# A change to a kernel

A Trainium2 kernel in raw Bass. Each change is traced through the code before it is run; then its result is given, and at the end why.

## The inputs

From the reference program:

~~~python
kernel_name = 'mk_vit_tower_postln_d2_tok_img256_r4_fbe535'
~~~

The reference program's inputs, by name, type and shape:

~~~text
x: float32 [4, 64, 56, 56]
L0_tok_W1: float32 [576, 64]
L0_tok_b1: float32 [64]
L0_tok_W2: float32 [64, 576]
L0_tok_b2: float32 [576]
L0_tok_W3: float32 [576, 64]
L0_tok_b3: float32 [64]
L0_attn_norm1_g: float32 [64]
L0_attn_norm1_b: float32 [64]
L0_attn_conv_w: float32 [64, 1, 3]
L0_attn_conv_b: float32 [64]
L0_attn_in_proj_w: float32 [256, 64]
L0_attn_ssm_conv_w: float32 [128, 1, 4]
L0_attn_ssm_conv_b: float32 [128]
L0_attn_x_proj_w: float32 [68, 128]
L0_attn_dt_proj_w: float32 [128, 4]
L0_attn_dt_proj_b: float32 [128]
L0_attn_A_log: float32 [128, 32]
L0_attn_Dp: float32 [128]
L0_attn_out_proj_w: float32 [64, 128]
L0_attn_norm2_g: float32 [64]
L0_attn_norm2_b: float32 [64]
L0_attn_mlp_w1: float32 [256, 64]
L0_attn_mlp_b1: float32 [256]
L0_attn_mlp_w2: float32 [64, 256]
L0_attn_mlp_b2: float32 [64]
L0_ffn_W1: float32 [64, 256]
L0_ffn_b1: float32 [256]
L0_ffn_Wg: float32 [256, 8]
L0_ffn_bg: float32 [8]
L0_ffn_Wd: float32 [8, 256, 64]
L0_ffn_bd: float32 [8, 64]
L1_attn_W_qkv: float32 [64, 192]
L1_attn_b_qkv: float32 [192]
L1_ffn_attention_mask: float32 [8, 1, 1, 1024]
L1_ffn_wr: float32 [64, 1]
L1_ffn_br: float32 [1]
L1_ffn_w1: float32 [64, 256]
L1_ffn_b1: float32 [256]
L1_ffn_w2: float32 [256, 64]
L1_ffn_b2: float32 [64]
~~~

## The kernel

This version passes the check below. Parts that the changes do not touch are left out, as marked.

~~~python
from contextlib import ExitStack
import concourse.bass as bass
import numpy as np
from concourse import mybir
ALU = mybir.AluOpType
ACT = mybir.ActivationFunctionType
F32 = mybir.dt.float32
BF16 = mybir.dt.bfloat16
U32 = mybir.dt.uint32
AX_X = mybir.AxisListType.X
B, C, IMG = 4, 64, 56
L = IMG * IMG
T = B * L
ROWS = 8
CH = ROWS * IMG
NJ = L // CH
PW = IMG + 2
E, N_STATE, DT_RANK = 128, 32, 4
# ... lines 19 to 21 left out
EPS = 1e-5
LEAD = 2
def pairs(eng):
    with eng.Fori(0, 2) as half:
        with eng.Fori(0, NJ) as j:
            yield half * NJ + j, half, j
class Done:
    def __init__(self, sem, lead=LEAD):
        self.sem, self.lead = sem, lead
    def start(self, eng):
        eng.sem_inc(self.sem, self.lead)
    def wait(self, eng, n):
# ... lines 34 to 39 stand in the diff
    def at(self, iteration):
        self.base, self.k = iteration * self.per, 0
    def __call__(self, ins):
        ins.then_inc(self.sem, 1)
        self.k += 1
        assert self.k <= self.per
        self.eng.wait_ge(self.sem, self.base + self.k)
class Place:
    def __init__(self, nc, stage, ctx, sems):
        self.nc, self.stage, self.ctx, self.sems = nc, stage, ctx, sems
    def sb(self, name, shape, dt=F32):
        return self.ctx.enter_context(self.nc.sbuf_tensor(f"sb_{self.stage}_{name}", shape, dt))
    def bank(self, name, dt=F32):
        return self.ctx.enter_context(self.nc.psum_tensor(f"{self.stage}_{name}", [128, 512], dt))
    def sem(self, name):
        self.sems.append(self.nc.alloc_semaphore(name=f"{self.stage}_{name}"))
        return self.sems[-1]
# ... lines 57 to 79 left out
def tokenize(nc, sems, A):
    NT, RING = 5, 4
    STEPS = B * NT
    with ExitStack() as ctx:
# ... lines 84 to 94 left out
        w_in, cleared = m.sem("w_in"), m.sem("cleared")
# ... lines 96 to 106 left out
        def _(sp):
# ... lines 108 to 115 left out
            with sp.Fori(0, NJ) as j:
                for b in range(B):
                    prods.wait_free(sp, j * STEPS + (b * NT + NT - 1))
                    base = j * (ROWS * PW)
                    for tile, lo, off, ln in ((left, 0, 0, 580), (left, 64, 1, 579),
                                              (right, 0, 2, 578), (right, 64, PW + 2, 520)):
                        sp.dma_start(tile[lo:lo + 64, b, 0:ln],
                                     A["xpad"][b][:, bass.ds(base + off, ln)]).then_inc(patches_in[b], 16)
        @block.tensor
        def _(pe):
# ... lines 126 to 128 left out
            pe.wait_ge(cleared, 1)
# ... lines 130 to 156 left out
        def _(act):
# ... lines 158 to 161 left out
            act.wait_ge(cleared, 1)
            def relu(j, b):
# ... lines 164 to 168 left out
                act.activation(h1[0:C, b % 2, :], psH[b % 2][0:C, 0:CH], ACT.Relu, bias=b1[:]).then_inc(hidden.sem, 1)
            def finish(j, b):
                out_mm.wait(act, j * STEPS + (b * NT + NT - 1))
                act.wait_ge(h0_out[b], j * 16)
                act.activation(h0[:, b, :], psO[b % 2][0:C, 0:CH], ACT.Identity, bias=b3[:]).then_inc(h0_done.sem, 1)
            with act.Fori(0, NJ) as j:
                relu(j, 0)
                for q in range(STEPS):
# ... lines 177 to 180 left out
                    act.activation(gate[0:r, q % RING, :], psS[q % RING][0:r, 0:CH], ACT.Sigmoid,
                                   bias=b2[0:r, k:k + 1]).then_inc(gates.sem, 1)
# ... lines 183 to 188 left out
        def _(dve):
            prods.start(dve)
            dve.memset(h1[C:128, :, :], 0.0).then_inc(cleared, 1)
            with dve.Fori(0, NJ) as j:
                for q in range(STEPS):
# ... lines 194 to 199 left out
                    dve.tensor_tensor(gated[0:r, q % RING, :].rearrange("c (r w) -> c r w", w=IMG), patch(b, k),
                                      gate[0:r, q % RING, :].rearrange("c (r w) -> c r w", w=IMG),
                                      ALU.mult).then_inc(prods.sem, 1)
# ... lines 203 to 210 left out
NCH = 392
UNITS = 4
def layer_norm(nc, sems, A, name, src, dst, affine=None, pad=0, router=False):
    with ExitStack() as ctx:
# ... lines 215 to 217 left out
        x, sq, y, ln, rstd, nrm = (m.sb(n, [128, UNITS, NCH]) for n in ("x", "sq", "y", "ln", "rstd", "nrm"))
        ps_cen = [m.bank(f"ps_cen{u}") for u in range(UNITS)]
        ps_var = [m.bank(f"ps_var{u}") for u in range(UNITS)]
        w_in, ready, padded = m.sem("w_in"), m.sem("ready"), m.sem("padded")
        x_in = [m.sem(f"x_in{u}") for u in range(UNITS)]
        y_out = [m.sem(f"y_out{u}") for u in range(UNITS)]
        cen_mm, var_mm, squares, lns = (m.done(n, UNITS) for n in ("cen_mm", "var_mm", "squares", "lns"))
        wr, br, w_row = m.sb("wr", [128, 128]), m.sb("br", [2, 1]), m.sb("w_row", [2, UNITS, NCH])
        w_mm, w_read = m.done("w_mm", UNITS), m.done("w_read", UNITS)
        w_out = [m.sem(f"w_out{u}") for u in range(UNITS)] if router else None
        rstds, nrms, y_done = (m.done(n, UNITS) for n in ("rstds", "nrms", "y_done"))
        block = ctx.enter_context(nc.Block())
# ... lines 230 to 238 stand in the diff
        @block.sync
        def _(sp):
            sp.dma_start(center[:], A["c_center"]).then_inc(w_in, 16)
            sp.dma_start(mean[:], A["c_mean"]).then_inc(w_in, 16)
            sp.dma_start(eps[:], A["c_eps"]).then_inc(w_in, 16)
            if affine is not None:
                for i, a in enumerate(affine):
                    for s in range(2):
                        sp.dma_start(gb[C * s:C * s + C, i:i + 1], A[a]).then_inc(w_in, 16)
            if router:
                sp.dma_start(wr[:], A["wr"]).then_inc(w_in, 16)
                sp.dma_start(br[:], A["br"]).then_inc(w_in, 16)
            for k, u in units(sp):
                cen_mm.wait_free(sp, k * UNITS + u)
                for s in range(2):
                    sp.dma_start(x[C * s:C * s + C, u, :], A[src][:, columns(k, u, s, L, 0)]).then_inc(x_in[u], 16)
        @block.tensor
        def _(pe):
            cen_mm.start(pe)
# ... lines 258 to 275 stand in the diff
        @block.scalar
        def _(act):
            for d in (squares, lns, rstds):
# ... lines 279 to 296 stand in the diff
        @block.vector
        def _(dve):
            nrms.start(dve)
            y_done.start(dve)
            w_read.start(dve)
# ... lines 302 to 309 stand in the diff
                    if affine is None:
                        dve.wait_ge(y_out[u], k * 32)
                        if router:
                            w_mm.wait_free(dve, k * UNITS + u)
# ... lines 314 to 326 stand in the diff
                                      ALU.add).then_inc(y_done.sem, 1)
        @block.gpsimd
        def _(pool):
            if pad:
                pool.wait_ge(ready, 1)
                for b in range(B):
                    for at in (b * span, b * span + pad + L):
                        pool.dma_start(A[dst][:, at:at + pad], zero[:, 0:pad],).then_inc(padded, 16)
                pool.wait_ge(padded, 16 * 2 * B)
            for k, u in units(pool):
                (nrms if affine is None else y_done).wait(pool, k * UNITS + u)
                if router:
                    w_read.wait(pool, k * UNITS + u)
                for s in range(2):
                    pool.dma_start(A[dst][:, columns(k, u, s, span, pad)], y[C * s:C * s + C, u, :]).then_inc(y_out[u], 16)
                if router:
                    for s in range(2):
                        pool.dma_start(A["w"][:, columns(k, u, s, L, 0)], w_row[s:s + 1, u, :]).then_inc(w_out[u], 16)
            for u in range(UNITS):
                if router:
                    pool.wait_ge(w_out[u], 32 * ITER)
                pool.wait_ge(y_out[u], 32 * ITER)
U_ROW, B_ROW, C_ROW, SZ_ROW, DTP_ROW = range(5)
def in_projection(nc, sems, A):
    with ExitStack() as ctx:
        m = Place(nc, "inp", ctx, sems)
        cw, cb = m.sb("cw", [C, 3]), m.sb("cb", [C, 1])
        w_in_proj = m.sb("w_in_proj", [C, 2 * E])
        sw, sbias = m.sb("sw", [E, 4]), m.sb("sbias", [E, 1])
        w_b, w_c = m.sb("w_b", [E, 128]), m.sb("w_c", [E, 128])
        w_dtr, w_dt, dt_b = m.sb("w_dtr", [E, DT_RANK]), m.sb("w_dt", [DT_RANK, E]), m.sb("dt_b", [E, 1])
        win = m.sb("win", [C, B, CH + 2])
        hc = m.sb("hc", [C, B, CH])
        xin = m.sb("xin", [E, B, CH + 3])
        cacc = m.sb("cacc", [E, B, CH])
        res, dtr = m.sb("res", [E, B, 5, CH]), m.sb("dtr", [DT_RANK, B, CH])
        ps_x = [m.bank(f"ps_x{p}") for p in range(2)]
        ps_z = [m.bank(f"ps_z{p}") for p in range(2)]
        ps_b, ps_c, ps_r, ps_d = m.bank("ps_b"), m.bank("ps_c"), m.bank("ps_r"), m.bank("ps_d")
        w_in = m.sem("w_in")
        win_in = [m.sem(f"win_in{b}") for b in range(B)]
        out = [m.sem(f"out{b}") for b in range(B)]
        hc_done, xz_mm, x_read, u_done = (m.done(n, B) for n in ("hc_done", "xz_mm", "x_read", "u_done"))
# ... lines 370 to 376 stand in the diff
                   (w_dt, "dt_proj_w"), (dt_b, "dt_proj_b")]
        NW = 16 * len(weights)
        @block.sync
        def _(sp):
            for t, a in weights:
                sp.dma_start(t[:], A[a]).then_inc(w_in, 16)
            with sp.Fori(0, NJ) as j:
                for b in range(B):
                    hc_done.wait_free(sp, j * B + b)
                    sp.dma_start(win[:, b, :],
                                 A["hn"][:, bass.ds(j * CH + b * (L + 4) + 1, CH + 2)]).then_inc(win_in[b], 16)
        @block.vector
        def _(dve):
            for d in (hc_done, x_read, conv_done):
                d.start(dve)
            dve.memset(xin[:, :, CH:CH + 3], 0.0).then_inc(cleared, 1)
# ... lines 393 to 480 stand in the diff
                for b in range(B):
                    dt_done.wait(pool, j * B + b)
                    pool.dma_start(A["mamba"][:, :, bass.ds(j * CH + b * L, CH)], res[:, b, :, :]).then_inc(out[b], 16)
            for b in range(B):
                pool.wait_ge(out[b], 16 * NJ)
def step_sizes(nc, sems, A):
    with ExitStack() as ctx:
        m = Place(nc, "dts", ctx, sems)
# ... lines 489 to 502 stand in the diff
        def _(sp):
            with sp.Fori(0, ITER) as k:
                for i in range(NU):
                    cols = bass.ds(k * (NU * CH) + i * CH, CH)
                    vals.wait_free(sp, k * NU + i)
                    for t, row in ((x, DTP_ROW), (u, U_ROW)):
                        sp.dma_start(t[:, i, :], A["mamba"][:, row, cols]).then_inc(x_in[i], 16)
        @block.scalar
        def _(act):
# ... lines 512 to 570 stand in the diff
                for i in range(NU):
                    all_done.wait(pool, k * NU + i)
                    pool.dma_start(A["dt_parts"][:, :, :, bass.ds(k * (NU * CH) + i * CH, CH)].rearrange("e v i t -> e (v i) t"),
                                   parts[:, i, :, :, :].rearrange("e v i t -> e (v i) t")).then_inc(out[i], 16)
            for i in range(NU):
                pool.wait_ge(out[i], 16 * ITER)
def selective_scan(nc, sems, A):
    G = E // DT_RANK
    RING = 8
    Y_LAG, SCAN_LAG = 6, 1
    order_of = [8 * (i % 4) + i // 4 for i in range(G)]
    with ExitStack() as ctx:
# ... lines 583 to 585 left out
        a_neg, dp = m.sb("a_neg", [128, G]), m.sb("dp", [E, 1])
        dtq, duq = m.sb("dtq", [96, 2, 4, CH], BF16), m.sb("duq", [96, 2, 4, CH], BF16)
        mid = m.sb("mid", [E, 2, DTP_ROW, CH])
# ... lines 589 to 593 left out
        y1, yz = m.sb("y1", [E, 2, CH]), m.sb("yz", [E, 2, CH])
# ... lines 595 to 597 left out
        w_in, a_ready, cleared = m.sem("w_in"), m.sem("a_ready"), m.sem("cleared")
# ... lines 599 to 606 left out
        def _(sp):
            for t, a in ((sel, "c_sel"), (ysel, "c_ysel"), (a_neg, "A_log"), (dp, "Dp")):
                sp.dma_start(t[:], A[a]).then_inc(w_in, 16)
            with sp.Fori(0, NJ) as j:
                for b in range(B):
# ... lines 612 to 618 left out
                    sp.dma_start(mid[:, p, :, :], A["mamba"][:, 0:DTP_ROW, cols]).then_inc(c_in[p], 16)
# ... lines 620 to 647 left out
        def _(act):
# ... lines 649 to 651 left out
            act.activation(a_neg[:], a_neg[:], ACT.Exp).then_inc(a_ready, 1)
# ... lines 653 to 655 left out
            act.wait_ge(cleared, 1)
            kept.start(act)
            with act.Fori(0, NJ) as j:
                for i in range(B * G + 2):
                    if i < B * G:
# ... lines 661 to 663 left out
                        act.activation(decay[:, i % RING, :], ps_dt[i % 2][:, 0:CH], ACT.Exp,
                                       scale=a_neg[:, g:g + 1]).then_inc(decays.sem, 1)
                    if i >= 2:
                        scans.wait(act, j * (B * G) + (i - 2))
                        act.activation(last[:, i - 2:i - 1], h[:, (i - 2) % RING, CH - 1:CH],
                                       ACT.Copy).then_inc(kept.sem, 1)
        @block.vector
        def _(dve):
            for d in (driven, scans, y_done):
                d.start(dve)
            dve.memset(last[:], 0.0).then_inc(cleared, 1)
            dve.wait_ge(w_in, 64)
            order = Order(dve, steps, B)
            def finish(j, b):
                p = b % 2
                y_mm.wait(dve, j * (B * G) + (b * G + G - 1))
                order(dve.scalar_tensor_tensor(y1[:, p, :], mid[:, p, U_ROW, :], dp[:], ps_y[p][:, 0:CH], ALU.mult, ALU.add))
                dve.wait_ge(out[p], (j * 2 + b // 2) * 16)
                dve.tensor_tensor(yz[:, p, :], y1[:, p, :], mid[:, p, SZ_ROW, :], ALU.mult).then_inc(y_done.sem, 1)
            with dve.Fori(0, NJ) as j:
                order.at(j)
                for i in range(B * G + SCAN_LAG):
                    if i < B * G:
# ... lines 687 to 691 left out
                        dve.tensor_tensor(drive[:, i % RING, :], ps_du[i % 4][:, 0:CH], mid[:, b % 2, B_ROW, :],
                                          ALU.mult).then_inc(driven.sem, 1)
                    if i >= SCAN_LAG:
# ... lines 695 to 700 left out
                        dve.tensor_tensor_scan(h[:, i2 % RING, :], decay[:, i2 % RING, :], drive[:, i2 % RING, :],
                                               last[:, i2:i2 + 1], ALU.mult, ALU.add).then_inc(scans.sem, 1)
# ... lines 703 to 706 left out
        def _(pool):
# ... lines 708 to 711 left out
            with pool.Fori(0, NJ) as j:
                for i in range(B * G):
# ... lines 714 to 716 left out
                    pool.tensor_tensor(ch[:, i % RING, :], h[:, i % RING, :], mid[:, b % 2, C_ROW, :],
                                       ALU.mult).then_inc(weighted.sem, 1)
# ... lines 719 to 723 left out
def out_projection(nc, sems, A):
    with ExitStack() as ctx:
        m = Place(nc, "outp", ctx, sems)
        w = m.sb("w", [E, C])
        yz, h0, h1 = m.sb("yz", [E, 2, CH]), m.sb("h0", [C, 2, CH]), m.sb("h1", [C, 2, CH])
        ps = [m.bank(f"ps{p}") for p in range(2)]
        w_in = m.sem("w_in")
        x_in = [m.sem(f"x_in{p}") for p in range(2)]
# ... lines 732 to 735 left out
        def _(sp):
            sp.dma_start(w[:], A["out_proj_w"]).then_inc(w_in, 16)
            with sp.Fori(0, T // CH // 2) as k:
                for p in range(2):
                    added.wait_free(sp, k * 2 + p)
                    for t, a in ((yz, "yz"), (h0, "h0")):
                        sp.dma_start(t[:, p, :], A[a][:, bass.ds(k * (2 * CH) + p * CH, CH)]).then_inc(x_in[p], 16)
        @block.tensor
        def _(pe):
            mm.start(pe)
            pe.wait_ge(w_in, 16)
            with pe.Fori(0, T // CH // 2) as k:
                for p in range(2):
                    pe.wait_ge(x_in[p], k * 32 + 32)
# ... lines 750 to 752 left out
        def _(dve):
            added.start(dve)
            with dve.Fori(0, T // CH // 2) as k:
                for p in range(2):
                    dve.wait_ge(x_in[p], k * 32 + 32)
                    dve.wait_ge(out[p], k * 16)
                    mm.wait(dve, k * 2 + p)
                    dve.tensor_tensor(h1[:, p, :], ps[p][0:C, 0:CH], h0[:, p, :], ALU.add).then_inc(added.sem, 1)
# ... lines 761 to 768 left out
def mlp(nc, sems, A, name, src, dst, weights, func, table, adds=(), gate=None):
    U = 4
    with ExitStack() as ctx:
# ... lines 772 to 783 left out
        x_in = [m.sem(f"x_in{u}") for u in range(U)]
# ... lines 785 to 788 left out
        n_in = 16 * (1 + len(adds) + (gate is not None))
        K = T // CH // U
        @block.sync
        def _(sp):
# ... lines 793 to 797 left out
            with sp.Fori(0, K) as k:
                for u in range(U):
                    cols = bass.ds(k * (U * CH) + u * CH, CH)
                    y_done.wait_free(sp, k * U + u)
                    sp.dma_start(x[0:C, u, :], A[src][:, cols]).then_inc(x_in[u], 16)
                    for i, a in enumerate(adds):
                        sp.dma_start(more[:, u, i, :], A[a][:, cols]).then_inc(x_in[u], 16)
                    if gate is not None:
                        sp.dma_start(g[:, u, :], A[gate][:, cols]).then_inc(x_in[u], 16)
        @block.tensor
        def _(pe):
# ... lines 809 to 812 left out
            with pe.Fori(0, K) as k:
                for i in range(U + 1):
                    if i < U:
                        n, p = k * U + i, i % 2
                        pe.wait_ge(x_in[i], k * n_in + n_in)
# ... lines 818 to 822 left out
                        if gate is not None:
# ... lines 824 to 834 left out
        def _(act):
# ... lines 836 to 839 left out
            with act.Fori(0, K) as k:
                for u in range(U):
# ... lines 842 to 844 left out
                    for i in range(2):
                        a = act.activation(hid[:, p, i, :], ps_h[p][i][:, 0:CH], func, bias=b1[:, i:i + 1])
                    a.then_inc(hidden.sem, 1)
                    if gate is not None:
                        gate_mm.wait(act, n)
                        y_read.wait_free(act, n)
                        act.activation(gs[:, u, :], ps_g[p][0:C, 0:CH], ACT.Copy).then_inc(gates.sem, 1)
        @block.vector
        def _(dve):
# ... lines 854 to 858 left out
            with dve.Fori(0, K) as k:
                for i in range(U + 1):
                    if i < U:
# ... lines 862 to 865 left out
                        if gate is None:
# ... lines 867 to 889 left out
def experts(nc, sems, A):
    TT, NTT, U = 112, 4, 4
    with ExitStack() as ctx:
# ... lines 893 to 909 left out
        x_in = [m.sem(f"x_in{u}") for u in range(U)]
# ... lines 911 to 1032 left out
        def _(dve):
# ... lines 1034 to 1038 left out
            order = Order(dve, steps, U * 9)
            def add(k, c):
# ... lines 1041 to 1099 left out
KT = 128
NKT = -(-L // KT)
# ... lines 1102 to 1105 left out
STAIR = 1664
# ... lines 1107 to 1110 left out
def qkv(nc, sems, A):
# ... lines 1112 to 1114 left out
    with ExitStack() as ctx:
# ... lines 1116 to 1119 left out
        qk, rest = m.sb("qk", [2 * C, 2, CH]), m.sb("rest", [2 * C, 2, CH])
        parts = m.sb("parts", [2 * C, 2, 3, CH], BF16)
# ... lines 1122 to 1128 left out
        x_in = [m.sem(f"x_in{p}") for p in range(2)]
# ... lines 1130 to 1186 left out
        def _(dve):
# ... lines 1188 to 1193 left out
            order = Order(dve, steps, 4 * 2 * NJ)
# ... lines 1195 to 1244 left out
class Cut:
# ... lines 1246 to 1255 left out
        self.parts = max(sum(t == u for u, _, _ in self.maxima) for t in range(NKT))
# ... lines 1257 to 1264 left out
    def order(self, attend=True, maxima=True):
        done, end, joined_at = 0, 0.93 * self.NG, None
        for i in range(self.NG + WEIGH_LAG if attend else 0):
            for h in range(2):
                if h == 0 and i < self.NG:
                    yield "scores", i
                if h == 1 and i >= WEIGH_LAG:
                    yield "weigh", i - WEIGH_LAG
                    if self.last[i - WEIGH_LAG]:
                        yield "copy", i - WEIGH_LAG
                upto = min(self.NM, round(self.NM * (i + h / 2 + 0.5) / end)) if maxima else 0
                for r in range(done, upto):
                    yield "maxima", r
                if maxima and done < self.NM <= upto:
                    yield "join", 0
                    joined_at = i
                done = upto
            if i - 1 == joined_at:
                yield "turn", 0
        if not attend:
            yield from (("maxima", r) for r in range(self.NM))
            yield "join", 0
            yield "turn", 0
# ... lines 1288 to 1292 left out
def attention(nc, sems, A):
    half, n_heads = L // 2, B * HEADS
    with ExitStack() as ctx:
# ... lines 1296 to 1303 left out
        neg, parts = m.sb("neg", [NKT, 2, KT]), m.sb("parts", [NKT, 2, 2, KT], BF16)
        NP, NS, NR = 5, 2, 3
# ... lines 1306 to 1336 left out
        def work(cut):
# ... lines 1338 to 1354 left out
            def pe_head(pe, n, it, p, attend, maxima, load):
# ... lines 1356 to 1362 left out
                for step, i in cut.order(attend, maxima):
                    if step == "scores":
# ... lines 1365 to 1368 left out
                        for u, kt in enumerate(tiles):
# ... lines 1370 to 1372 left out
                            mult = pe.matmul(dst, kb2[:, p, k0:k0 + KT], qb2[:, p, q0:q0 + CH],
                                             start=True, stop=lo >= hi)
                            if lo < hi:
                                at = STAIR + lo - k0
                                mult = pe.matmul(dst[:, lo - q0:hi - q0], ident[:], stair_kq[:, at:at + hi - lo],
                                                 start=False, stop=True)
                        mult.then_inc(score_mm.sem, 1)
                    elif step == "weigh":
# ... lines 1381 to 1385 left out
                        for u, kt in enumerate(tiles):
                            k = kt % 4
                            mult = pe.matmul(ps_o[32 * k:32 * k + 32, 0:CH], vh[:, p, kt, :], prob[:, s, u, :],
                                             start=kt < 4, stop=kt >= n_tiles - 4, tile_position=(0, 32 * k))
                        mult.then_inc(pv_mm.sem, 1)
                    elif step == "maxima":
# ... lines 1392 to 1397 left out
                        mult = pe.matmul(ps_m[s][:, 0:k1 - k0], qb1[:, q, q0:q0 + KT], kb1[:, q, k0:k1],
                                         start=True, stop=not masked)
                        if masked:
                            at = STAIR + lo - q0
                            mult = pe.matmul(ps_m[s][:, lo - k0:k1 - k0], (ident_low if q0 < half else ident)[:],
# ... lines 1403 to 1504 left out
def add_attention(nc, sems, A):
    R, NR = 96, HEADS * 4 * (HD + 1) // 96
    with ExitStack() as ctx:
# ... lines 1508 to 1510 left out
        ln, rec, y, t3 = (m.sb(n, [C, B, CH]) for n in ("ln", "rec", "y", "t3"))
        ps = [m.bank(f"ps{b}") for b in range(B)]
        w_in = m.sem("w_in")
        x_in = [m.sem(f"x_in{b}") for b in range(B)]
# ... lines 1515 to 1528 left out
        def _(pe):
            mm.start(pe)
            pe.wait_ge(w_in, 16)
            with pe.Fori(0, NJ) as j:
                for b in range(B):
                    pe.wait_ge(x_in[b], j * 64 + 64)
                    quots.wait_free(pe, j * B + b)
                    for i in range(NR):
                        mult = pe.matmul(ps[b][:, 0:CH], pick[:, i, :], o[:, b, i, :], start=i == 0, stop=i == NR - 1)
# ... lines 1538 to 1577 left out
def pick_tokens(nc, sems, A):
    W = L // 32
    with ExitStack() as ctx:
        m = Place(nc, "pick", ctx, sems)
        w, hit = m.sb("w", [128, W]), m.sb("hit", [128, W])
        group, before = m.sb("group", [128, 128]), m.sb("before", [128, 128])
        key, bit = m.sb("key", [128, 1], U32), m.sb("bit", [128, 1], U32)
        cand, flip, edge = m.sb("cand", [128, 1], U32), m.sb("flip", [128, 1], U32), m.sb("edge", [128, 1], U32)
        count, enough = m.sb("count", [128, 1]), m.sb("enough", [128, 1], U32)
# ... lines 1587 to 1770 left out
~~~

## The check

Each version is built for the chip and then run in the instruction-level simulator with its race detector on. The run must end, and the outputs must be finite and agree with the reference within bounds. A version can fail by a data race, a semaphore race, a deadlock, NaN or inf, wrong values, a read of memory that it has not written, or a refusal by the build. The simulator fills memory that was never written with NaN and refuses most reads of bytes that still belong to an earlier tile.

## Change 1, to the kernel above

~~~diff
--- before.py
+++ after.py
@@ -34,6 +34,14 @@
         eng.wait_ge(self.sem, n + (1 + self.lead))
     def wait_free(self, eng, n, depth=None):
         eng.wait_ge(self.sem, n + (1 + self.lead - (depth or self.lead)))
+def flow(eng, count, per, lag):
+    for u in range(per):
+        yield lambda d, u=u: (0, u - d) if u >= d else None
+    with eng.Fori(1, count) as k:
+        for u in range(per):
+            yield lambda d, u=u: (k, u - d) if u >= d else (k - 1, u - d + per)
+    for u in range(lag):
+        yield lambda d, u=u: (count - 1, u - d + per) if u < d else None
 class Order:
     def __init__(self, eng, sem, per_iteration):
         self.eng, self.sem, self.per = eng, sem, per_iteration
@@ -230,9 +238,9 @@
         n_w = 3 + (0 if affine is None else 4) + (2 if router else 0)
         span = L + 2 * pad
         ITER = L // NCH // 2
-        def units(eng, skew=0):
+        def units(eng):
             with eng.Fori(0, ITER) as k:
-                for u in range(UNITS + skew):
+                for u in range(UNITS):
                     yield k, u
         def columns(k, u, s, width, first):
             return bass.ds(k * (2 * NCH) + (u // 2 * NCH + (2 * s + u % 2) * width + first), NCH)
@@ -258,18 +266,19 @@
             var_mm.start(pe)
             w_mm.start(pe)
             pe.wait_ge(w_in, 16 * n_w)
-            for k, u in units(pe, 4 if router else 2):
-                if u < UNITS:
+            for item in flow(pe, ITER, UNITS, 4 if router else 2):
+                if item(0):
+                    k, u = item(0)
                     pe.wait_ge(x_in[u], k * 32 + 32)
                     nrms.wait_free(pe, k * UNITS + u)
                     pe.matmul(ps_cen[u][:, 0:NCH], center[:], x[:, u, :], start=True, stop=True).then_inc(cen_mm.sem, 1)
-                if 2 <= u < UNITS + 2:
-                    v = u - 2
+                if item(2):
+                    k, v = item(2)
                     squares.wait(pe, k * UNITS + v)
                     (w_read if router else lns).wait_free(pe, k * UNITS + v)
                     pe.matmul(ps_var[v][:, 0:NCH], mean[:], sq[:, v, :], start=True, stop=True).then_inc(var_mm.sem, 1)
-                if router and u >= 4:
-                    v = u - 4
+                if router and item(4):
+                    k, v = item(4)
                     lns.wait(pe, k * UNITS + v)
                     nrms.wait(pe, k * UNITS + v)
                     pe.matmul(ps_var[v][:, 0:NCH], wr[:], y[:, v, :], start=True, stop=True).then_inc(w_mm.sem, 1)
@@ -279,18 +288,19 @@
                 d.start(act)
             act.preload_act_table_set("natural_log_exp_and_others")
             act.wait_ge(w_in, 16 * n_w)
-            for k, u in units(act, 3):
-                if u < UNITS:
+            for item in flow(act, ITER, UNITS, 3):
+                if item(0):
+                    k, u = item(0)
                     cen_mm.wait(act, k * UNITS + u)
                     var_mm.wait_free(act, k * UNITS + u)
                     act.activation(sq[:, u, :], ps_cen[u][:, 0:NCH], ACT.Square).then_inc(squares.sem, 1)
-                if 2 <= u < UNITS + 2:
-                    v = u - 2
+                if item(2):
+                    k, v = item(2)
                     var_mm.wait(act, k * UNITS + v)
                     rstds.wait_free(act, k * UNITS + v)
                     act.activation(ln[:, v, :], ps_var[v][:, 0:NCH], ACT.Ln, bias=eps[:]).then_inc(lns.sem, 1)
-                if u >= 3:
-                    v = u - 3
+                if item(3):
+                    k, v = item(3)
                     lns.wait(act, k * UNITS + v)
                     nrms.wait_free(act, k * UNITS + v)
                     act.activation(rstd[:, v, :], ln[:, v, :], ACT.Exp, scale=-0.5).then_inc(rstds.sem, 1)
@@ -302,8 +312,9 @@
             if pad:
                 dve.memset(zero[:], 0.0).then_inc(ready, 1)
             dve.wait_ge(w_in, 16 * n_w)
-            for k, u in units(dve, 2 if router else 1):
-                if u < UNITS:
+            for item in flow(dve, ITER, UNITS, 3 if router else 1):
+                if item(0):
+                    k, u = item(0)
                     squares.wait(dve, k * UNITS + u)
                     rstds.wait(dve, k * UNITS + u)
                     out = nrm if affine is not None else y
@@ -314,13 +325,13 @@
                     else:
                         y_done.wait_free(dve, k * UNITS + u)
                     dve.tensor_tensor(out[:, u, :], ps_cen[u][:, 0:NCH], rstd[:, u, :], ALU.mult).then_inc(nrms.sem, 1)
-                if u >= 2 and router:
-                    v = u - 2
+                if router and item(3):
+                    k, v = item(3)
                     w_mm.wait(dve, k * UNITS + v)
                     dve.wait_ge(w_out[v], k * 32)
                     dve.tensor_scalar(w_row[:, v, :], ps_var[v][0:2, 0:NCH], br[:], None, ALU.add).then_inc(w_read.sem, 1)
-                if u >= 1 and affine is not None:
-                    v = u - 1
+                if affine is not None and item(1):
+                    k, v = item(1)
                     nrms.wait(dve, k * UNITS + v)
                     dve.wait_ge(y_out[v], k * 32)
                     dve.tensor_scalar(y[:, v, :], nrm[:, v, :], gb[:, 0:1], gb[:, 1:2], ALU.mult,
@@ -370,7 +381,7 @@
         conv_done, z_done = m.done("conv_done", B), m.done("z_done", B)
         bcr_mm, bc_done, dtr_done, dt_mm, dt_done = (m.done(n, B) for n in ("bcr_mm", "bc_done", "dtr_done",
                                                                             "dt_mm", "dt_done"))
-        dve_steps, cleared = m.sem("dve_steps"), m.sem("cleared")
+        dve_steps, dve_steps2, cleared = m.sem("dve_steps"), m.sem("dve_steps2"), m.sem("cleared")
         block = ctx.enter_context(nc.Block())
         weights = [(cw, "conv_w"), (cb, "conv_b"), (w_in_proj, "in_proj_w"), (sw, "ssm_conv_w"),
                    (sbias, "ssm_conv_b"), (w_b, "xp_b"), (w_c, "xp_c"), (w_dtr, "xp_dt"),
@@ -393,88 +404,93 @@
             dve.wait_ge(w_in, NW)
             dve.tensor_scalar(cw[:, 1:2], cw[:, 1:2], 1.0, None, ALU.add).then_inc(cleared, 1)
             dve.wait_ge(cleared, 2)
-            order = Order(dve, dve_steps, 6 * B)
-            with dve.Fori(0, NJ) as j:
-                order.at(j)
-                for i in range(B + 1):
-                    if i < B:
-                        n = j * B + i
-                        dve.wait_ge(win_in[i], j * 16 + 16)
-                        xz_mm.wait_free(dve, n)
-                        a = hc[:, i, :]
-                        order(dve.tensor_scalar(a, win[:, i, 0:CH], cw[:, 0:1], cb[:, 0:1], ALU.mult, ALU.add))
-                        order(dve.scalar_tensor_tensor(a, win[:, i, 1:CH + 1], cw[:, 1:2], a, ALU.mult, ALU.add))
-                        dve.scalar_tensor_tensor(a, win[:, i, 2:CH + 2], cw[:, 2:3], a, ALU.mult,
-                                                 ALU.add).then_inc(hc_done.sem, 1)
-                    if i >= 1:
-                        b = i - 1
-                        n = j * B + b
-                        order(dve.tensor_copy(xin[:, b, 0:3], xin[:, b, CH:CH + 3]))
-                        xz_mm.wait(dve, n)
-                        dve.tensor_copy(xin[:, b, 3:CH + 3], ps_x[b % 2][:, 0:CH]).then_inc(x_read.sem, 1)
-                        x_read.wait(dve, n)
-                        u_done.wait_free(dve, n)
-                        a = cacc[:, b, :]
-                        order(dve.tensor_scalar(a, xin[:, b, 0:CH], sw[:, 0:1], sbias[:], ALU.mult, ALU.add))
-                        for k in (1, 2):
-                            order(dve.scalar_tensor_tensor(a, xin[:, b, k:CH + k], sw[:, k:k + 1], a,
-                                                           ALU.mult, ALU.add))
-                        dve.scalar_tensor_tensor(a, xin[:, b, 3:CH + 3], sw[:, 3:4], a, ALU.mult,
-                                                 ALU.add).then_inc(conv_done.sem, 1)
+            order, order2 = Order(dve, dve_steps, 2), Order(dve, dve_steps2, 4)
+            for item in flow(dve, NJ, B, 1):
+                if item(0):
+                    j, i = item(0)
+                    n = j * B + i
+                    order.at(n)
+                    dve.wait_ge(win_in[i], j * 16 + 16)
+                    xz_mm.wait_free(dve, n)
+                    a = hc[:, i, :]
+                    order(dve.tensor_scalar(a, win[:, i, 0:CH], cw[:, 0:1], cb[:, 0:1], ALU.mult, ALU.add))
+                    order(dve.scalar_tensor_tensor(a, win[:, i, 1:CH + 1], cw[:, 1:2], a, ALU.mult, ALU.add))
+                    dve.scalar_tensor_tensor(a, win[:, i, 2:CH + 2], cw[:, 2:3], a, ALU.mult,
+                                             ALU.add).then_inc(hc_done.sem, 1)
+                if item(1):
+                    j, b = item(1)
+                    n = j * B + b
+                    order2.at(n)
+                    order2(dve.tensor_copy(xin[:, b, 0:3], xin[:, b, CH:CH + 3]))
+                    xz_mm.wait(dve, n)
+                    dve.tensor_copy(xin[:, b, 3:CH + 3], ps_x[b % 2][:, 0:CH]).then_inc(x_read.sem, 1)
+                    x_read.wait(dve, n)
+                    u_done.wait_free(dve, n)
+                    a = cacc[:, b, :]
+                    order2(dve.tensor_scalar(a, xin[:, b, 0:CH], sw[:, 0:1], sbias[:], ALU.mult, ALU.add))
+                    for k in (1, 2):
+                        order2(dve.scalar_tensor_tensor(a, xin[:, b, k:CH + k], sw[:, k:k + 1], a,
+                                                        ALU.mult, ALU.add))
+                    dve.scalar_tensor_tensor(a, xin[:, b, 3:CH + 3], sw[:, 3:4], a, ALU.mult,
+                                             ALU.add).then_inc(conv_done.sem, 1)
         @block.tensor
         def _(pe):
             for d in (xz_mm, bcr_mm, dt_mm):
                 d.start(pe)
             pe.wait_ge(w_in, NW)
-            with pe.Fori(0, NJ) as j:
-                for i in range(B + 2):
-                    if i < B:
-                        n, p = j * B + i, i % 2
-                        hc_done.wait(pe, n)
-                        x_read.wait_free(pe, n, 2)
-                        z_done.wait_free(pe, n, 2)
-                        pe.matmul(ps_x[p][:, 0:CH], w_in_proj[:, 0:E], hc[:, i, :], start=True, stop=True)
-                        pe.matmul(ps_z[p][:, 0:CH], w_in_proj[:, E:2 * E], hc[:, i, :], start=True,
-                                  stop=True).then_inc(xz_mm.sem, 1)
-                    if 1 <= i < B + 1:
-                        n, u = j * B + (i - 1), res[:, i - 1, U_ROW, :]
-                        u_done.wait(pe, n)
-                        bc_done.wait_free(pe, n, 1)
-                        dtr_done.wait_free(pe, n, 1)
-                        pe.matmul(ps_b[:, 0:CH], w_b[:], u, start=True, stop=True)
-                        pe.matmul(ps_c[:, 0:CH], w_c[:], u, start=True, stop=True)
-                        pe.matmul(ps_r[0:DT_RANK, 0:CH], w_dtr[:], u, start=True, stop=True).then_inc(bcr_mm.sem, 1)
-                    if i >= 2:
-                        n = j * B + (i - 2)
-                        dtr_done.wait(pe, n)
-                        dt_done.wait_free(pe, n, 1)
-                        pe.matmul(ps_d[:, 0:CH], w_dt[:], dtr[:, i - 2, :], start=True, stop=True).then_inc(dt_mm.sem, 1)
+            for item in flow(pe, NJ, B, 2):
+                if item(0):
+                    j, i = item(0)
+                    n, p = j * B + i, i % 2
+                    hc_done.wait(pe, n)
+                    x_read.wait_free(pe, n, 2)
+                    z_done.wait_free(pe, n, 2)
+                    pe.matmul(ps_x[p][:, 0:CH], w_in_proj[:, 0:E], hc[:, i, :], start=True, stop=True)
+                    pe.matmul(ps_z[p][:, 0:CH], w_in_proj[:, E:2 * E], hc[:, i, :], start=True,
+                              stop=True).then_inc(xz_mm.sem, 1)
+                if item(1):
+                    j, b = item(1)
+                    n, u = j * B + b, res[:, b, U_ROW, :]
+                    u_done.wait(pe, n)
+                    bc_done.wait_free(pe, n, 1)
+                    dtr_done.wait_free(pe, n, 1)
+                    pe.matmul(ps_b[:, 0:CH], w_b[:], u, start=True, stop=True)
+                    pe.matmul(ps_c[:, 0:CH], w_c[:], u, start=True, stop=True)
+                    pe.matmul(ps_r[0:DT_RANK, 0:CH], w_dtr[:], u, start=True, stop=True).then_inc(bcr_mm.sem, 1)
+                if item(2):
+                    j, b = item(2)
+                    n = j * B + b
+                    dtr_done.wait(pe, n)
+                    dt_done.wait_free(pe, n, 1)
+                    pe.matmul(ps_d[:, 0:CH], w_dt[:], dtr[:, b, :], start=True, stop=True).then_inc(dt_mm.sem, 1)
         @block.scalar
         def _(act):
             for d in (u_done, z_done, bc_done, dtr_done, dt_done):
                 d.start(act)
             act.preload_act_table_set("silu_and_others")
             act.wait_ge(w_in, NW)
-            with act.Fori(0, NJ) as j:
-                for i in range(B + 2):
-                    if i < B:
-                        n = j * B + i
-                        xz_mm.wait(act, n)
-                        act.wait_ge(out[i], j * 16)
-                        act.activation(res[:, i, SZ_ROW, :], ps_z[i % 2][:, 0:CH], ACT.Silu).then_inc(z_done.sem, 1)
-                    if 1 <= i < B + 1:
-                        n, b = j * B + (i - 1), i - 1
-                        conv_done.wait(act, n)
-                        act.activation(res[:, b, U_ROW, :], cacc[:, b, :], ACT.Silu).then_inc(u_done.sem, 1)
-                        bcr_mm.wait(act, n)
-                        act.activation(dtr[:, b, :], ps_r[0:DT_RANK, 0:CH], ACT.Copy).then_inc(dtr_done.sem, 1)
-                        act.activation(res[:, b, B_ROW, :], ps_b[:, 0:CH], ACT.Copy)
-                        act.activation(res[:, b, C_ROW, :], ps_c[:, 0:CH], ACT.Copy).then_inc(bc_done.sem, 1)
-                    if i >= 2:
-                        n, b = j * B + (i - 2), i - 2
-                        dt_mm.wait(act, n)
-                        act.activation(res[:, b, DTP_ROW, :], ps_d[:, 0:CH], ACT.Identity,
-                                       bias=dt_b[:]).then_inc(dt_done.sem, 1)
+            for item in flow(act, NJ, B, 2):
+                if item(0):
+                    j, i = item(0)
+                    n = j * B + i
+                    xz_mm.wait(act, n)
+                    act.wait_ge(out[i], j * 16)
+                    act.activation(res[:, i, SZ_ROW, :], ps_z[i % 2][:, 0:CH], ACT.Silu).then_inc(z_done.sem, 1)
+                if item(1):
+                    j, b = item(1)
+                    n = j * B + b
+                    conv_done.wait(act, n)
+                    act.activation(res[:, b, U_ROW, :], cacc[:, b, :], ACT.Silu).then_inc(u_done.sem, 1)
+                    bcr_mm.wait(act, n)
+                    act.activation(dtr[:, b, :], ps_r[0:DT_RANK, 0:CH], ACT.Copy).then_inc(dtr_done.sem, 1)
+                    act.activation(res[:, b, B_ROW, :], ps_b[:, 0:CH], ACT.Copy)
+                    act.activation(res[:, b, C_ROW, :], ps_c[:, 0:CH], ACT.Copy).then_inc(bc_done.sem, 1)
+                if item(2):
+                    j, b = item(2)
+                    n = j * B + b
+                    dt_mm.wait(act, n)
+                    act.activation(res[:, b, DTP_ROW, :], ps_d[:, 0:CH], ACT.Identity,
+                                   bias=dt_b[:]).then_inc(dt_done.sem, 1)
         @block.gpsimd
         def _(pool):
             with pool.Fori(0, NJ) as j:
@@ -489,14 +505,14 @@
         NU = 4
         x, u = m.sb("x", [E, NU, CH]), m.sb("u", [E, NU, CH])
         e, w, lw = m.sb("e", [E, NU, CH]), m.sb("w", [E, NU, CH]), m.sb("lw", [E, NU, CH])
-        lost, top = m.sb("lost", [E, CH]), m.sb("top", [E, NU, CH])
+        lost, ln, top = m.sb("lost", [E, CH]), m.sb("ln", [E, CH]), m.sb("top", [E, NU, CH])
         val, rest = m.sb("val", [E, NU, 2, CH]), m.sb("rest", [E, NU, 2, CH])
         parts = m.sb("parts", [E, NU, 2, 3, CH], BF16)
         x_in = [m.sem(f"x_in{i}") for i in range(NU)]
         out = [m.sem(f"out{i}") for i in range(NU)]
         e_done, w_done, l_done, vals, firsts, rests, seconds, all_done = (
             m.done(n, NU) for n in ("e_done", "w_done", "l_done", "vals", "firsts", "rests", "seconds", "all_done"))
-        act_steps, dve_steps = m.sem("act_steps"), m.sem("dve_steps")
+        act_steps, dve_steps, dve_steps2 = m.sem("act_steps"), m.sem("dve_steps"), m.sem("dve_steps2")
         block = ctx.enter_context(nc.Block())
         ITER = T // CH // NU
         @block.sync
@@ -512,59 +528,61 @@
             for d in (e_done, l_done, firsts, seconds):
                 d.start(act)
             act.preload_act_table_set("natural_log_exp_and_others")
-            order = Order(act, act_steps, NU)
-            with act.Fori(0, ITER) as k:
-                order.at(k)
-                for i in range(NU + 3):
-                    if i < NU:
-                        act.wait_ge(x_in[i], k * 32 + 32)
-                        vals.wait_free(act, k * NU + i)
-                        order(act.activation(e[:, i, :], x[:, i, :], ACT.Abs))
-                        act.activation(e[:, i, :], e[:, i, :], ACT.Exp, scale=-1.0).then_inc(e_done.sem, 1)
-                    if 1 <= i < NU + 1:
-                        w_done.wait(act, k * NU + (i - 1))
-                        act.activation(lw[:, i - 1, :], w[:, i - 1, :], ACT.Ln).then_inc(l_done.sem, 1)
-                    if 2 <= i < NU + 2:
-                        v = i - 2
-                        vals.wait(act, k * NU + v)
-                        act.wait_ge(out[v], k * 16)
-                        act.activation(parts[:, v, :, 0, :], val[:, v, :, :], ACT.Copy).then_inc(firsts.sem, 1)
-                    if i >= 3:
-                        v = i - 3
-                        rests.wait(act, k * NU + v)
-                        act.activation(parts[:, v, :, 1, :], rest[:, v, :, :], ACT.Copy).then_inc(seconds.sem, 1)
+            order = Order(act, act_steps, 1)
+            for item in flow(act, ITER, NU, 3):
+                if item(0):
+                    k, i = item(0)
+                    order.at(k * NU + i)
+                    act.wait_ge(x_in[i], k * 32 + 32)
+                    vals.wait_free(act, k * NU + i)
+                    order(act.activation(e[:, i, :], x[:, i, :], ACT.Abs))
+                    act.activation(e[:, i, :], e[:, i, :], ACT.Exp, scale=-1.0).then_inc(e_done.sem, 1)
+                if item(1):
+                    k, v = item(1)
+                    w_done.wait(act, k * NU + v)
+                    act.activation(lw[:, v, :], w[:, v, :], ACT.Ln).then_inc(l_done.sem, 1)
+                if item(2):
+                    k, v = item(2)
+                    vals.wait(act, k * NU + v)
+                    act.wait_ge(out[v], k * 16)
+                    act.activation(parts[:, v, :, 0, :], val[:, v, :, :], ACT.Copy).then_inc(firsts.sem, 1)
+                if item(3):
+                    k, v = item(3)
+                    rests.wait(act, k * NU + v)
+                    act.activation(parts[:, v, :, 1, :], rest[:, v, :, :], ACT.Copy).then_inc(seconds.sem, 1)
         @block.vector
         def _(dve):
             for d in (w_done, vals, rests, all_done):
                 d.start(dve)
-            order = Order(dve, dve_steps, 4 * NU)
-            with dve.Fori(0, ITER) as k:
-                order.at(k)
-                for i in range(NU + 3):
-                    if i < NU:
-                        e_done.wait(dve, k * NU + i)
-                        l_done.wait_free(dve, k * NU + i)
-                        dve.tensor_scalar(w[:, i, :], e[:, i, :], 1.0, None, ALU.add).then_inc(w_done.sem, 1)
-                        w_done.wait(dve, k * NU + i)
-                        order(dve.scalar_tensor_tensor(lost[:], w[:, i, :], -1.0, e[:, i, :], ALU.add, ALU.subtract))
-                        order(dve.scalar_tensor_tensor(top[:, i, :], x[:, i, :], 0.0, lost[:], ALU.max, ALU.subtract))
-                    if 1 <= i < NU + 1:
-                        v = i - 1
-                        l_done.wait(dve, k * NU + v)
-                        all_done.wait_free(dve, k * NU + v)
-                        order(dve.scalar_tensor_tensor(lost[:], w[:, v, :], 1.0, lw[:, v, :], ALU.is_gt, ALU.mult))
-                        order(dve.tensor_tensor(val[:, v, 0, :], top[:, v, :], lost[:], ALU.add))
-                        dve.tensor_tensor(val[:, v, 1, :], val[:, v, 0, :], u[:, v, :], ALU.mult).then_inc(vals.sem, 1)
-                    if 2 <= i < NU + 2:
-                        v = i - 2
-                        firsts.wait(dve, k * NU + v)
-                        dve.tensor_tensor(rest[:, v, :, :], val[:, v, :, :], parts[:, v, :, 0, :],
-                                          ALU.subtract).then_inc(rests.sem, 1)
-                    if i >= 3:
-                        v = i - 3
-                        seconds.wait(dve, k * NU + v)
-                        dve.tensor_tensor(parts[:, v, :, 2, :], rest[:, v, :, :], parts[:, v, :, 1, :],
-                                          ALU.subtract).then_inc(all_done.sem, 1)
+            order, order2 = Order(dve, dve_steps, 2), Order(dve, dve_steps2, 2)
+            for item in flow(dve, ITER, NU, 3):
+                if item(0):
+                    k, i = item(0)
+                    order.at(k * NU + i)
+                    e_done.wait(dve, k * NU + i)
+                    l_done.wait_free(dve, k * NU + i)
+                    dve.tensor_scalar(w[:, i, :], e[:, i, :], 1.0, None, ALU.add).then_inc(w_done.sem, 1)
+                    w_done.wait(dve, k * NU + i)
+                    order(dve.scalar_tensor_tensor(lost[:], w[:, i, :], -1.0, e[:, i, :], ALU.add, ALU.subtract))
+                    order(dve.scalar_tensor_tensor(top[:, i, :], x[:, i, :], 0.0, lost[:], ALU.max, ALU.subtract))
+                if item(1):
+                    k, v = item(1)
+                    order2.at(k * NU + v)
+                    l_done.wait(dve, k * NU + v)
+                    all_done.wait_free(dve, k * NU + v)
+                    order2(dve.scalar_tensor_tensor(ln[:], w[:, v, :], 1.0, lw[:, v, :], ALU.is_gt, ALU.mult))
+                    order2(dve.tensor_tensor(val[:, v, 0, :], top[:, v, :], ln[:], ALU.add))
+                    dve.tensor_tensor(val[:, v, 1, :], val[:, v, 0, :], u[:, v, :], ALU.mult).then_inc(vals.sem, 1)
+                if item(2):
+                    k, v = item(2)
+                    firsts.wait(dve, k * NU + v)
+                    dve.tensor_tensor(rest[:, v, :, :], val[:, v, :, :], parts[:, v, :, 0, :],
+                                      ALU.subtract).then_inc(rests.sem, 1)
+                if item(3):
+                    k, v = item(3)
+                    seconds.wait(dve, k * NU + v)
+                    dve.tensor_tensor(parts[:, v, :, 2, :], rest[:, v, :, :], parts[:, v, :, 1, :],
+                                      ALU.subtract).then_inc(all_done.sem, 1)
         @block.gpsimd
         def _(pool):
             with pool.Fori(0, ITER) as k:
~~~

### Trace

**Step 1. The diff in order.**
- `flow` added: a prologue with k = 0 over `per` units, a `Fori(1, count)`, then `lag` epilogue units.
- `layer_norm`: `units` loses `skew` and still serves sp and pool.
- LN tensor: `cen_mm` at distance 0, `var_mm` at 2, `w_mm` at 4. Banks `ps_cen[u]`, `ps_var[v]`.
- LN scalar: Square at 0, Ln at 2, Exp at 3.
- LN vector: normalise at 0, router bias at 3 (before: 2), affine at 1.
- `in_projection`: new semaphore `dve_steps2`; DVE, PE and ACT loops use `flow` with lags 1, 2, 2.
- `step_sizes`: new buffer `ln`, semaphore `dve_steps2`; ACT and DVE use `flow` with lag 3.

**Step 2. Does `flow` visit each item once?** Take per = 4, count = 4, d = 4. The prologue has u = 0..3, so `if u >= d` gives None throughout. The loop at k = 1 gives (0, 0)..(0, 3), and at k = 3 gives (2, 0)..(2, 3). The epilogue with lag 4 gives (3, 0)..(3, 3). For d = 2 the prologue gives (0, 0), (0, 1), the loop at k = 1 gives (0, 2), (0, 3), (1, 0), (1, 1), and the epilogue gives (3, 2), (3, 3) at u = 0, 1, then None. For d = 3 with lag 3 the epilogue gives (3, 1), (3, 2), (3, 3). The tuple (0, 0) is non-empty and so true. Every item appears once, and the default `u=u` binds each lambda properly.

**Step 3. Meaning of the counters.** `wait` asks for n + 1 + lead, and `wait_free` for n + 1 when no depth is given. `start` adds lead. With lead 4, `w_read.wait_free(pe, 4)` asks for 5 while the start value is 4. It therefore requires one real increment, that of w_read item 0. `ITER` = 3136 // 392 // 2 = 4, so each layer norm has items 0..15 and item 4 exists.

**Step 4. Layer norm without the router.** Let s be the global unit step. DVE at s does nrm(s), then y(s-1) when affine. nrm(3) needs Exp(3), which ACT does at s = 6 after Square(6) and Ln(4). Square(6) needs cen(6), which needs nrms(2), and var(2), which PE issued at s = 4. Ln(4) needs var(4), which PE issues at s = 6 after cen(6); its `wait_free` names `lns` and asks for 5, but `lns.start` gave 4, so Ln(0) is needed, and that was issued on ACT at s = 2. All of these precede nrm(3). The chain moves. The bank `ps_cen[2]` is reused by cen(6) only after nrms(2), and nrm(2) in turn waited for `squares`, so the ACT read had finished too.

**Step 5. Layer norm with the router: who frees `ps_var`?** The line `(w_read if router else lns).wait_free(pe, k * UNITS + v)` makes var(n) wait for w_read(n-4). The only increment of `w_read` besides its start is DVE's `dve.tensor_scalar(w_row...).then_inc(w_read.sem, 1)`, now under `item(3)`. First trips on DVE:
- s = 0, 1, 2: nrm(0), nrm(1), nrm(2), no w_read item.
- s = 3: nrm(3), then w_read(0).
- s = 4: nrm(4), then w_read(1).

So w_read(0) stands behind nrm(3) in the DVE stream. Can nrm(3) finish before var(4)?

**Step 6. Following nrm(3).** `rstds.wait(dve, 3)` needs Exp(3). ACT's units:
- s = 5: Square(5), Ln(3), Exp(2).
- s = 6: Square(6), Ln(4), Exp(3).

Exp(3) stands behind Ln(4), whose `var_mm.wait(act, 4)` asks for 4 + 1 + 4 = 9, five real var_mm increments, the fifth being var(4). PE's units:
- s = 5: cen(5), var(3), w_mm(1).
- s = 6: cen(6), var(4), w_mm(2).

var(4) waits for `w_read` ≥ 5. The semaphore stands at 4, because w_read(0) has not been issued. The ring is closed: nrm(3) needs Exp(3), Exp(3) follows Ln(4), Ln(4) needs var(4), var(4) needs w_read(0), and w_read(0) follows nrm(3). An engine's wait blocks its own stream, and the Trainium skill's overview says each engine has its own instruction stream and meets the others only through semaphores. Nothing can step around.

**Step 7. Can an earlier arrival loosen the ring?** w_mm(0) is issued on PE at s = 4 after nrms(0), so its data is ready; only DVE's position holds w_read(0) back. In the old form the skew of 2 put w_read(0) after nrm(2), and each iteration drained within itself, so var(4) came after w_read(0) to w_read(3). The new distance 3, with ring depth 4 and Ln one item ahead of Exp, uses up the slack. At distance 2, w_read(0) would precede nrm(3), so the value 3 is the deciding detail. No timing enters.

**Step 8. `in_projection`.** DVE at s: hc(s), then item s-1. PE xz(s) needs hc(s), x_read(s-2) and z_done(s-2), all from DVE and ACT steps no later than s. bcr(s-1) needs u_done(s-1), issued by ACT at s after z(s), which needs xz(s), already issued. dt(s-2) needs dtr(s-2) from ACT at s-1. No ring. `order` counts 2 per item, `order2` 4 per item, and each wraps exactly that many instructions on its own semaphore.

**Step 9. `step_sizes`.** The old shared `lost` is split into `lost` and `ln` (448 × 4 bytes more per partition). `ln` is written and then read behind `order2`. ACT at s needs DVE's vals(s-2) and rests(s-3), both from DVE s-1; DVE at s needs ACT's Ln(s-1), firsts(s-2) and seconds(s-3), from ACT s, which come after w_done(s-1). These chains advance. `top[i]` is rewritten four units later, after `val` has read it in order.

**Step 10. Weighing.** The call with `router=True` is in lines left out, but `w_row`, `wr` and `A["w"]` exist for it. If it is made, the ring of step 6 closes at item 3 on every schedule. No race or bad value was found on the way. The forecast is a hang in the router's layer norm: DVE at `rstds.wait` for item 3, ACT at `var_mm.wait` for item 4, PE at `w_read.wait_free` for item 4.

Verdict before the run: it deadlocks (chance of passing: 3 in 100).

### Result

The version deadlocked.

~~~text
DeadlockException: Deadlock detected!
simulate(): machine quiescent with 9 timeline(s) still parked — deadlock:
  Core 0: ACT waits for PE, PE waits for DVE, DVE waits for ACT.
  The program has branches, so an instruction said to be still to come may never run.
  Core 0: ACT is stuck at I-27242 (EventSemaphore, just before kernel.py:301): ln5_var_mm (Sem112) is 8 and must be >= 9. PE I-27088 (Matmult, kernel.py:279) adds 1 on each pass of its loop, and PE is stuck in that loop at I-27120; 5 more instructions would add to it.
  Core 0: PE is stuck at I-27120 (Matmult, kernel.py:279): ln5_w_read (Sem116) is 4 and must be >= 5. DVE I-27305 (TensorScalarPtr, kernel.py:332) would add 1, but comes 3 instructions after I-27301, where DVE is stuck; 7 more instructions would add to it.
  Core 0: DVE is stuck at I-27301 (EventSemaphore, just before kernel.py:327): ln5_rstds (Sem121) is 7 and must be >= 8. ACT I-27216 (Activation, kernel.py:306) adds 1 on each pass of its loop, and ACT is stuck in that loop at I-27242; 6 more instructions would add to it.
  Core 0: PL is stuck at I-28969 (FusedRegOps, just before kernel.py:352): ln5_w_read (Sem116) is 4 and must be >= 5. DVE I-27305 (TensorScalarPtr, kernel.py:332) would add 1, but comes 3 instructions after I-27301, where DVE is stuck; 7 more instructions would add to it.
  Core 0: SP is stuck at I-28959 (FusedRegOps, just before kernel.py:262): ln5_cen_mm (Sem111) is 11 and must be >= 12. PE I-27077 (Matmult, kernel.py:274) adds 1 on each pass of its loop, and PE is stuck in that loop at I-27120; 3 more instructions would add to it.
~~~

## Trying a fix

Step 6 found this ring. ACT wants `ln5_var_mm` at 9 for Ln(4), PE wants `ln5_w_read` at 5 for var(4), DVE wants `ln5_rstds` at 8 for nrm(3). PL and SP wait behind it. `item(3)` set it off; step 7's distance 2 restores the order.

~~~diff
--- before.py
+++ after.py
@@ -313,5 +313,5 @@
                 dve.memset(zero[:], 0.0).then_inc(ready, 1)
             dve.wait_ge(w_in, 16 * n_w)
-            for item in flow(dve, ITER, UNITS, 3 if router else 1):
+            for item in flow(dve, ITER, UNITS, 2 if router else 1):
                 if item(0):
                     k, u = item(0)
@@ -326,6 +326,6 @@
                         y_done.wait_free(dve, k * UNITS + u)
                     dve.tensor_tensor(out[:, u, :], ps_cen[u][:, 0:NCH], rstd[:, u, :], ALU.mult).then_inc(nrms.sem, 1)
-                if router and item(3):
-                    k, v = item(3)
+                if router and item(2):
+                    k, v = item(2)
                     w_mm.wait(dve, k * UNITS + v)
                     dve.wait_ge(w_out[v], k * 32)
~~~

w_read(0) now follows nrm(2). It needs w_mm(0), which PE issues behind cen(4) and var(2); neither needs nrm(3). Then var(4), Ln(4), Exp(3) and nrm(3) can follow, and the same distances hold for every item. The lag of 2 still drains items 14 and 15. No buffer or count changes. The remaining risk is a fault in a stage that the hang kept from running. Chance of passing: 93 in 100.

The patched version passed the check.

The run confirms that distance 2 removes the hang in `ln5` and that no later stage hid a second fault from this check; it was not run on a chip. The patch cures the fault. It gives up one unit of the slack that the change gave DVE before it waits for `w_mm`. Keeping distance 3 and putting the `item(3)` block ahead of the `item(0)` block would give the same order on DVE.

## Why change 1 failed

The rule is that a freeing increment must stand in its engine's stream before any wait that depends on the work it frees. It comes from the code's semaphore arithmetic and from the engines' separate instruction streams.

Before the change, `if u >= 2 and router:` put w_read(0) directly after nrm(2), so the same `wait_free` line was harmless. No schedule escapes the ring, so a chip would hang too (not run).

The trace in hindsight. The forecast was right, and steps 5 and 6 decided it; step 10 named the three engines of the ring and the waits they stop at.

Step 7 is false in one place: "var(4) came after w_read(0) to w_read(3)". In the old code `wait_free` for item 4 asks for 5, so it forced w_read(0) alone; w_read(1) to w_read(3) could still be pending. Its claim about distance 2 stands, and the patched version uses that distance.

Step 10 rested on a left-out `router=True` call. PE's wait on `ln5_w_read` settles it, because PE waits on that semaphore only when `router` is true. The patched version keeps the changed code of `in_projection` and `step_sizes` as it was and passes, which agrees with steps 8 and 9.

To carry over. When per-iteration skew is turned into a pipeline running across iterations, recompute for each ring `wait_free` where the freeing increment stands in its engine's stream. It must come before any wait that needs, through the other engines, the very work that `wait_free` holds back.
